# A change to a kernel

A Trainium2 kernel in Tile for eight cores. Each change is traced through the code before it is run; then its result is given, and at the end why.

## The inputs

From the reference program:

~~~python
kernel_name = 'mk_seq_preln_d1_jaxref_r4_d279df'
_drawn_inputs = setup_float32
def setup_float32(seed: int=0):
    np.random.seed(seed)
    _w = jnp.asarray
    def _L0_attn_setup():
        import jax, jax.numpy as jnp
        import numpy as np
        N_HEADS = 16
        def _rope_tables(C, d_head):
            i = jnp.arange(d_head // 2, dtype=jnp.float32)
            theta = jnp.power(10000.0, -2.0 * (i - 1.0) / d_head)
            ang = jnp.arange(C, dtype=jnp.float32)[:, None] * theta[None, :]
            return (jnp.cos(ang), jnp.sin(ang))
        def _rotate(t, cos, sin):
            te, to = (t[..., 0::2], t[..., 1::2])
            re = te * cos - to * sin
            ro = te * sin + to * cos
            return jnp.stack([re, ro], axis=-1).reshape(t.shape)
        key = jax.random.key(0)
        k1, k2, k3 = jax.random.split(key, 3)
        B, C, D = (2, 512, 256)
        x = jax.random.normal(k1, (B, C, D), dtype=jnp.float32)
        Wqkv = jax.random.normal(k2, (D, 3 * D), dtype=jnp.float32) * 0.02
        Wout = jax.random.normal(k3, (D, D), dtype=jnp.float32) * 0.02
        bout = jnp.zeros((D,), dtype=jnp.float32)
        return {'x': x, 'Wqkv': Wqkv, 'Wout': Wout, 'bout': bout}
    _L0_attn_in = _L0_attn_setup()
    def _L0_ffn_setup():
        import jax, jax.numpy as jnp
        import numpy as np
        D_MODEL = 256
        EXPERT_DIM = 128
        N_EXPERTS = 8
        TOP_K = 2
        def _sq_relu(h):
            return jnp.square(jax.nn.relu(h))
        key = jax.random.key(0)
        ks = jax.random.split(key, 6)
        s = 0.02
        x = jax.random.normal(ks[0], (2, 512, D_MODEL), dtype=jnp.float32)
        Ws1 = jax.random.normal(ks[1], (D_MODEL, EXPERT_DIM), dtype=jnp.float32) * s
        Ws2 = jax.random.normal(ks[2], (EXPERT_DIM, D_MODEL), dtype=jnp.float32) * s
        W1 = jax.random.normal(ks[3], (N_EXPERTS, D_MODEL, EXPERT_DIM), dtype=jnp.float32) * s
        W2 = jax.random.normal(ks[4], (N_EXPERTS, EXPERT_DIM, D_MODEL), dtype=jnp.float32) * s
        Wr = jax.random.normal(ks[5], (D_MODEL, N_EXPERTS), dtype=jnp.float32) * s
        return {'x': x, 'Ws1': Ws1, 'Ws2': Ws2, 'W1': W1, 'W2': W2, 'Wr': Wr}
    _L0_ffn_in = _L0_ffn_setup()
    _d = {'L0_attn_x': _L0_attn_in['x'], 'L0_attn_Wqkv': _L0_attn_in['Wqkv'], 'L0_attn_Wout': _L0_attn_in['Wout'], 'L0_attn_bout': _L0_attn_in['bout'], 'L0_ffn_Ws1': _L0_ffn_in['Ws1'], 'L0_ffn_Ws2': _L0_ffn_in['Ws2'], 'L0_ffn_W1': _L0_ffn_in['W1'], 'L0_ffn_W2': _L0_ffn_in['W2'], 'L0_ffn_Wr': _L0_ffn_in['Wr']}
    _x0 = _d['L0_attn_x']
    _d['L0_attn_x'] = jax.random.normal(jax.random.fold_in(jax.random.key(0), 1), (8, 1024, 256), dtype=_x0.dtype)
    del _x0
    return _d
def setup_float32(seed=0):
    import zlib
    import numpy as np
    out = dict(_drawn_inputs(seed))
    spreads = {'L0_attn_bout': (0.0, 0.1)}
    factors = {}
    for name, (base, spread) in spreads.items():
        noise = np.random.default_rng([zlib.crc32(name.encode()), seed]).standard_normal(out[name].shape)
        drawn = base * np.exp(spread * noise) if base else spread * noise
        out[name] = jnp.asarray(drawn.astype(out[name].dtype))
    for name, factor in factors.items():
        out[name] = (out[name] * factor).astype(out[name].dtype)
    return out
def setup_inputs():
    return {k: jnp.asarray(v).astype(jnp.bfloat16) for k, v in setup_float32(0).items()}
~~~

## The kernel

This version passes the check below.

~~~python
import ml_dtypes
import numpy as np
from concourse import mybir, bass
import concourse.tile as tile
AF = mybir.ActivationFunctionType
ALU = mybir.AluOpType
ET = mybir.EngineType
F32 = mybir.dt.float32
BF = mybir.dt.bfloat16
C, D, H, DH, E, F = 1024, 256, 16, 16, 8, 128
CORES = ("core_a", "core_b", "hbm")
CHUNKS = [(0, 2), (2, 2), (4, 2), (6, 1), (7, 1)]
STREAM = [(0, 0), (1, 0), (0, 1), (0, 2), (0, 3), (1, 1), (1, 2), (1, 3)] + [(c, g) for c in (2, 3, 4) for g in range(4)]
BIG = 1.0e30
EPS = 1e-5
def input_shard_spec():
    return {"L0_attn_x": (CORES, None, None)}
def _tables():
    i = np.arange(DH // 2, dtype=np.float32)
    theta = np.power(np.float32(10000.0), np.float32(-2.0) * (i - np.float32(1.0)) / np.float32(DH)).astype(np.float32)
    ang = (np.arange(C, dtype=np.float32)[:, None] * theta[None, :]).astype(np.float32)
    cos, sin = np.cos(ang.astype(np.float64)), np.sin(ang.astype(np.float64))
    cs = np.zeros((32, C), np.float32)
    for d in range(DH):
        cs[d] = cos[:, d // 2]
        cs[16 + d] = (-1.0 if d % 2 == 0 else 1.0) * sin[:, d // 2]
    cs = np.tile(cs, (4, 1))
    ident = np.eye(128, dtype=np.float32)
    perm = np.zeros((128, 128), np.float32)
    for b in range(4):
        for j in range(16):
            perm[32 * b + j, 32 * b + j] = 1.0
            perm[32 * b + (j ^ 1), 32 * b + 16 + j] = 1.0
    r = np.arange(128)
    dup = ((r[:, None] // 32 == r[None, :] // 32) & (r[:, None] % 16 == r[None, :] % 16)).astype(np.float32)
    sel = np.zeros((128, 8, 128), np.float32)
    for e in range(8):
        sel[e, e, :] = -BIG
    bf = ml_dtypes.bfloat16
    small = np.concatenate([ident, perm, dup], axis=1).astype(bf)
    return small, cs.astype(bf), sel.reshape(128, -1)[:8].astype(bf)
def _rounds(q0, nq):
    segs = [("d", kt, q0, nq) for kt in range(8)]
    segs += [("n", kt, max(q0, kt), q0 + nq - max(q0, kt)) for kt in reversed(range(q0 + nq))]
    rounds, cur, used = [], [], 0
    for s in segs:
        if used + s[3] > 4:
            rounds.append((cur, used * 128))
            cur, used = [], 0
        cur.append(s + (used * 128,))
        used += s[3]
    rounds.append((cur, used * 128))
    return rounds
def kernel(tc, ins, outs):
    nc = tc.nc
    out = outs[0]
    small_n, cs_n, sel_n = _tables()
    small_d = nc.inline_tensor(small_n)
    cs_d = nc.inline_tensor(cs_n)
    sel_d = nc.inline_tensor(sel_n)
    x_d = ins["L0_attn_x"]
    with (
        tc.tile_pool(name="const", bufs=1) as cp,
        tc.tile_pool(name="exps", bufs=16) as ep,
        tc.tile_pool(name="work", bufs=2) as wp,
        tc.tile_pool(name="dram", bufs=2, space=bass.MemoryType.DRAM) as dp_pool,
        tc.tile_pool(name="sc", bufs=3, space=bass.MemoryType.PSUM) as scp,
        tc.tile_pool(name="yb", bufs=1, space=bass.MemoryType.PSUM) as ybp,
        tc.tile_pool(name="ms", bufs=1, space=bass.MemoryType.PSUM) as msp,
        tc.manual_schedule(engines={ET.PE, ET.Activation, ET.DVE, ET.Pool}),
    ):
        x_sb = cp.tile([128, 8, D], BF, name="x_sb")
        xv = x_d[0].rearrange("(t p) d -> p t d", p=128)
        wqkv = cp.tile([128, 2, 3 * D], BF, name="wqkv")
        wv = ins["L0_attn_Wqkv"][:, :].rearrange("(k p) n -> p k n", p=128)
        small = cp.tile([128, 384], BF, name="small")
        cs = cp.tile([128, C], BF, name="cs")
        nc.sync.dma_start(out=x_sb[:, 0:2, :], in_=xv[:, 0:2, :])
        nc.scalar.dma_start(out=small[:], in_=small_d[:, :])
        nc.scalar.dma_start(out=wqkv[:], in_=wv)
        for t in range(1, 4):
            nc.sync.dma_start(out=x_sb[:, 2 * t:2 * t + 2, :], in_=xv[:, 2 * t:2 * t + 2, :])
        nc.sync.dma_start(out=cs[:], in_=cs_d[:, :])
        ident, perm, dup = small[:, 0:128], small[:, 128:256], small[:, 256:384]
        eps = cp.tile([128, 8], F32, name="eps")
        nc.vector.memset(eps[:], EPS)
        mhalf = cp.tile([128, 8], F32, name="mhalf")
        nc.vector.memset(mhalf[:], -0.5)
        warm = cp.tile([128, 8], F32, name="warm")
        nc.scalar.activation(warm[:], eps[:], AF.Exp)
        ones = cp.tile([1, 128], BF, name="ones")
        nc.vector.memset(ones[:], 1.0)
        pad1 = cp.tile([128, 64], BF, name="pad1")
        nc.vector.memset(pad1[:], 0.0)
        nc.vector.memset(pad1[:, 16:32], 1.0)
        nc.vector.memset(pad1[:, 48:64], 1.0)
        pad16 = cp.tile([128, 32], BF, name="pad16")
        nc.vector.memset(pad16[:], 1.0)
        warmp = cp.tile([128, 8], F32, name="warmp")
        nc.gpsimd.tensor_tensor(warmp[:, 0:1], eps[:, 0:1], mhalf[:, 0:1], op=ALU.pow)
        wz = cp.tile([128, 256], BF, name="wz")
        nc.vector.memset(wz[:], 0.5)
        cols = [0]
        fz = ybp.tile([128, 512], F32, name="ybt", tag="yb")
        def warm_up(n):
            for i in range(n):
                nc.tensor.matmul(fz[:, 0:256], wz[:, 0:128], wz[:], start=True, stop=True)
        def keep_warm(yb, n):
            for i in range(n):
                nc.tensor.matmul(yb[0:32, 256:512], wz[:, 0:32], wz[:], start=False, stop=True, skip_group_check=True)
        def mm4(o, w, rhs, start, stop):
            cols[0] += rhs.shape[-1]
            for r in range(4):
                nc.tensor.matmul(o[32 * r:32 * r + 32], w[:, 32 * r:32 * r + 32], rhs, start=start, stop=stop)
        def rstd_of(mv, n):
            ve = wp.tile([128, 8], F32, name="ve")
            nc.vector.tensor_scalar(ve[:, :n], mv[:, :n, 1], EPS, None, op0=ALU.add)
            rs = wp.tile([128, 8], F32, name="rs", bufs=4)
            nc.gpsimd.tensor_tensor(rs[:, :n], ve[:, :n], mhalf[:, :n], op=ALU.pow)
            return rs
        def stats(src, n):
            st = wp.tile([128, 2, 6], F32, name="st")
            mv = wp.tile([128, 2, 2], F32, name="mv", bufs=4)
            for j in range(n):
                nc.vector.bn_stats(st[:, j, :], src[:, j, :])
            for j in range(n):
                nc.vector.bn_aggr(mv[:, j, :], st[:, j, :])
            return mv, rstd_of(mv, n)
        def norm(src, n, mr=None, second=None):
            mv, rs = mr or stats(src, n)
            xn = wp.tile([128, 2, D], BF, name="xn", bufs=3)
            for j in range(n):
                (second if second is not None and j else nc.vector).tensor_scalar(xn[:, j, :], src[:, j, :], mv[:, j, 0:1], rs[:, j:j + 1], op0=ALU.subtract, op1=ALU.mult)
            return xn
        rawq = cp.tile([128, 4, C], BF, name="rawq")
        rawk = cp.tile([128, 4, C], BF, name="rawk")
        raws = (rawq, rawk)
        qp = cp.tile([128, 4, C], BF, name="qp")
        kp = cp.tile([128, 4, C], BF, name="kp")
        kd = cp.tile([128, 4, C], BF, name="kd")
        v = cp.tile([128, 8, H, 48], BF, name="v")
        xnT = cp.tile([128, 2, C], BF, name="xnT")
        kraw, qraw = rawk, rawq
        def misc():
            return msp.tile([128, 512], F32, name="mst", tag="ms")
        wqk = cp.tile([128, 2, 2, H, 32], BF, name="wqk")
        def prep_wqk():
            for s in range(2):
                for k in range(2):
                    src = wqkv[:, k, s * D + 64:(s + 1) * D].rearrange("p (h i two) -> p h i two", h=12, two=2)
                    dst = wqk[:, s, k, 4:].rearrange("p h (b i two) -> p h b i two", b=2, two=2)
                    nc.gpsimd.tensor_copy(dst[:, :, 0].rearrange("p h i two -> p h (i two)"), src.rearrange("p h i two -> p h (i two)"))
                    nc.gpsimd.tensor_copy(dst[:, :, 1, :, 0], src[:, :, :, 1])
                    nc.gpsimd.tensor_copy(dst[:, :, 1, :, 1], src[:, :, :, 0])
        def proj_mm(g, s, c0, n, ps):
            cols[0] += 2 * n
            for k in range(2):
                for r in range(4):
                    h = 4 * g + r
                    w = wqkv[:, k, s * D + h * 16:s * D + h * 16 + 32] if g == 0 else wqk[:, s, k, h, :]
                    nc.tensor.matmul(ps[32 * r:32 * r + 32, :n], w, xnT[:, k, c0:c0 + n], start=k == 0, stop=k == 1)
        def proj(g, s, hf):
            sl = slice(hf * 512, (hf + 1) * 512)
            ps = misc()
            proj_mm(g, s, hf * 512, 512, ps)
            nc.vector.tensor_copy(raws[s][:, g, sl], ps[:])
            if g:
                (nc.gpsimd if s else nc.vector).tensor_tensor((qp, kp)[s][:, g, sl], raws[s][:, g, sl], cs[:, sl], op=ALU.mult)
        def permute(g, s, c0, n):
            sl = slice(c0, c0 + n)
            ps = misc()
            mm4(ps[:, :n], perm, raws[s][:, g, sl], True, True)
            nc.vector.tensor_tensor((qp, kp)[s][:, g, sl], ps[:, :n], cs[:, sl], op=ALU.mult)
        def kdup(g, c0, n):
            sl = slice(c0, c0 + n)
            ps = misc()
            mm4(ps[:, :n], dup, kp[:, g, sl], True, True)
            nc.vector.tensor_copy(kd[:, g, sl], ps[:, :n])
        def vproj(t2):
            ps = misc()
            for j in range(2):
                t = t2 * 2 + j
                for k in range(2):
                    mm4(ps[:, j * 256:(j + 1) * 256], xnT[:, k, t * 128:(t + 1) * 128], wqkv[:, k, 2 * D:], k == 0, k == 1)
            nc.vector.tensor_copy(v[:, t2 * 2:t2 * 2 + 2, :, 16:32], ps[:].rearrange("p (t h d) -> p t h d", t=2, h=H))
        mr, xns = {}, {}
        def qstats(t):
            mr[t] = stats(x_sb[:, 2 * t:2 * t + 2, :], 2)
        def qnorm(t):
            xns[t] = norm(x_sb[:, 2 * t:2 * t + 2, :], 2, mr[t])
        def qT(t):
            xn = xns[t]
            tp = misc()
            tp = tp[:].bitcast(BF).rearrange("p (k t) -> p k t", k=4)
            for j in range(2):
                for k in range(2):
                    nc.tensor.transpose(tp[:, k, j * 128:(j + 1) * 128], xn[:, j, k * 128:(k + 1) * 128], ident)
            if t:
                nc.vector.tensor_copy(xnT[:, :, t * 256:(t + 1) * 256], tp[:, 0:2, :])
            else:
                nc.vector.tensor_copy(xnT[:, 0, 0:256], tp[:, 0, :])
                nc.scalar.copy(xnT[:, 1, 0:256], tp[:, 1, :])
        def qP(t):
            sl = slice(t * 256, (t + 1) * 256)
            if t == 0:
                ps = scp.tile([128, 2, 512], F32, name="sct", tag="sc")
                proj_mm(0, 0, 0, 256, ps[:, 0, :])
                nc.scalar.copy(rawq[:, 0, sl], ps[:, 0, 0:256])
                ps2 = scp.tile([128, 2, 512], F32, name="sct", tag="sc")
                proj_mm(0, 1, 0, 256, ps2[:, 0, :])
                nc.vector.tensor_copy(rawk[:, 0, sl], ps2[:, 0, 0:256])
            else:
                ps = ybp.tile([128, 512], F32, name="ybt", tag="yb") if t < 3 else misc()
                proj_mm(0, 1, t * 256, 256, ps[:, 256:512])
                nc.vector.tensor_copy(rawk[:, 0, sl], ps[:, 256:512])
                if t == 1:
                    proj_mm(0, 0, t * 256, 256, ps[:, 0:256])
                    nc.vector.tensor_copy(rawq[:, 0, sl], ps[:, 0:256])
        qstats(0)
        qstats(1)
        qnorm(0)
        warm_up(20)
        qT(0)
        qnorm(1)
        qstats(2)
        warm_up(3)
        qP(0)
        qT(1)
        warm_up(3)
        qnorm(2)
        wout = cp.tile([128, 2, 4, D], BF, name="wout")
        bout = cp.tile([1, D], BF, name="bout")
        w1 = cp.tile([128, 9, 2, F], BF, name="w1")
        w2 = cp.tile([128, 9, D], BF, name="w2")
        wr = cp.tile([128, 2, E], BF, name="wr")
        sel = cp.tile([8, 8, F], BF, name="sel")
        def late_loads():
            for r, j in [(r, j) for r in range(4) for j in range(2)]:
                nc.sync.dma_start(out=wout[32 * r + 16 * j:32 * r + 16 * j + 16, j, :, :], in_=ins["L0_attn_Wout"][:, :].rearrange("(g q p) n -> q p g n", g=4, q=4)[r])
            nc.sync.dma_start(out=boutb[:], in_=ins["L0_attn_bout"][:].rearrange("(a n) -> a n", a=1).partition_broadcast(128))
            nc.sync.dma_start(out=bout[:], in_=ins["L0_attn_bout"][:].rearrange("(a n) -> a n", a=1))
            nc.sync.dma_start(out=wr[:], in_=ins["L0_ffn_Wr"][:, :].rearrange("(k p) e -> p k e", p=128))
            nc.sync.dma_start(out=sel[:], in_=sel_d[:, :].rearrange("p (e f) -> p e f", e=8))
            nc.sync.dma_start(out=w1[:, 0], in_=ins["L0_ffn_Ws1"][:, :].rearrange("(k p) f -> p k f", p=128))
            for e in range(8):
                nc.sync.dma_start(out=w1[:, 1 + e], in_=ins["L0_ffn_W1"][e].rearrange("(k p) f -> p k f", p=128))
            nc.sync.dma_start(out=w2[:, 0], in_=ins["L0_ffn_Ws2"][:, :])
            nc.sync.dma_start(out=w2[:, 1:], in_=ins["L0_ffn_W2"][:, :, :].rearrange("e p d -> p e d"))
        xb = cp.tile([128, 7, D], F32, name="xb")
        boutb = cp.tile([128, D], BF, name="boutb")
        def add_bias(t):
            nc.gpsimd.tensor_tensor(xb[:, t, :], x_sb[:, t, :], boutb[:], op=ALU.add)
        def memsets():
            nc.gpsimd.memset(v[:, :, :, 0:16], 0.0)
            nc.gpsimd.memset(v[:, :, :, 32:48], 0.0)
            nc.gpsimd.memset(wout[:], 0.0)
            prep_wqk()
            late_loads()
        P = lambda *a: lambda: proj(*a)
        jobs = [
            [lambda: qP(1), lambda: qstats(3), lambda: qT(2), lambda: qnorm(3)],
            [lambda: qP(2), lambda: qT(3), memsets],
            [lambda: qP(3)],
            [lambda: permute(0, 1, 0, 512)],
            [lambda: permute(0, 0, 0, 512)],
            [lambda: kdup(0, 0, 512)],
            [lambda: vproj(0)],
            [lambda: vproj(1)],
            [P(1, 1, 0)],
            [P(1, 0, 0)],
            [P(1, 1, 1)],
            [lambda: kdup(1, 0, 512)],
        ]
        for g in (2, 3):
            jobs += [[P(g, 1, 0)], [P(g, 0, 0)], [P(g, 1, 1)], [lambda g=g: kdup(g, 0, 512)]]
        jobs += [[P(0, 0, 1)], [lambda: permute(0, 0, 512, 512)], [lambda: permute(0, 1, 512, 512)], [lambda: kdup(0, 512, 512)]]
        for g in range(1, 4):
            jobs += [[P(g, 0, 1)], [lambda g=g: kdup(g, 512, 512)]]
        jobs += [[lambda: vproj(2)], [lambda: vproj(3)]]
        for t in range(7):
            jobs[22 + t].insert(0, lambda t=t: add_bias(t))
        yn = cp.tile([128, 5, 4, 128], BF, name="yn")
        def scores(g, rnd):
            segs, used = rnd
            sc = [scp.tile([128, 2, 512], F32, name="sct", tag="sc") for _ in range(2)]
            for kind, kt, qt, n, c0 in segs:
                for r in range(4):
                    if kind == "d":
                        ks, qs, p = kraw, qraw, slice(32 * r, 32 * r + 16)
                    else:
                        ks, qs, p = kd, qp, slice(32 * r, 32 * r + 32)
                    nc.tensor.matmul(sc[r // 2][:, r % 2, c0:c0 + n * 128], ks[p, g, kt * 128:(kt + 1) * 128], qs[p, g, qt * 128:(qt + n) * 128], start=True, stop=True)
            ets = []
            for i in range(2):
                et = ep.tile([128, 2, 512], BF, name="et", tag="et")
                nc.scalar.activation(et[:, :, :used], sc[i][:, :, :used], AF.Exp, scale=0.25)
                for kind, kt, qt, n, c0 in segs:
                    if kind == "n" and kt == qt:
                        a = et[:, :, c0:c0 + 128]
                        nc.gpsimd.affine_select(out=a, in_=a, pattern=[[0, 2], [1, 128]], compare_op=ALU.is_ge, fill=0.0, base=0, channel_multiplier=-1)
                ets.append(et)
            return ets
        seen = set()
        dq, chain, late, live = [], [], [], []
        def fill():
            if jobs:
                for j in jobs.pop(0):
                    j()
        def accumulate(c, g, rnd, ets, yb, last):
            q0, nq = CHUNKS[c]
            segs, used = rnd
            parts = [(kind, kt, qt + i - q0, c0 + i * 128) for kind, kt, qt, n, c0 in segs for i in range(n)]
            for m, (kind, kt, j, c0) in enumerate(parts):
                for r in range(4):
                    rhs = ets[r // 2][:, r % 2, c0:c0 + 128]
                    a = 16 - 16 * j
                    if kind == "d":
                        lhs = (pad1[:, 32:64] if j else pad1[:, 16:48]) if nq == 2 else pad16[:]
                    else:
                        lhs = v[:, kt, 4 * g + r, a:a + 32]
                    st = (c, g, r) not in seen
                    seen.add((c, g, r))
                    o0 = 128 if kind == "d" else 0
                    nc.tensor.matmul(yb[32 * r:32 * r + 32, o0:o0 + 128], lhs, rhs, start=st, stop=last and m == len(parts) - 1, skip_group_check=True)
        recs = {}
        def early_rec(c, g, yb):
            recs[c, g] = wp.tile([128, 128], F32, name="rec")
            dq.append(lambda: nc.vector.reciprocal(recs[c, g][:], yb[:, 128:256]))
        def finish(c, g, yb):
            if (c, g) in recs:
                while dq:
                    dq.pop(0)()
                nc.vector.tensor_tensor(yn[:, c, g, :], yb[:, 0:128], recs[c, g][:], op=ALU.mult)
                return
            ys = wp.tile([128, 256], F32, name="ys")
            rec = wp.tile([128, 128], F32, name="rec0")
            nc.vector.tensor_copy(ys[:], yb[:, 0:256])
            def norm_part():
                nc.vector.reciprocal(rec[:], ys[:, 128:256])
                nc.vector.tensor_tensor(yn[:, c, g, :], ys[:, 0:128], rec[:], op=ALU.mult)
            dq.append(norm_part)
        def post(c):
            q0, nq = CHUNKS[c]
            tail = c == len(CHUNKS) - 1
            S = {}
            n = nq * 128
            def j_wout(j):
                if j == 0:
                    S["x1"] = wp.tile([128, 2, D], F32, name="x1")
                ps = misc()
                for g in range(4):
                    mm4(ps[:, 0:256], yn[:, c, g, :], wout[:, j, g, :], g == 0, g == 3)
                nc.vector.tensor_tensor(S["x1"][:, j, :], ps[:, 0:256], xb[:, q0 + j, :], op=ALU.add)
                if j == nq - 1:
                    S["mr"] = stats(S["x1"], nq)
            def j_xn():
                S["xn"] = norm(S["x1"], nq, S["mr"])
            def j_xT():
                S["xT"] = wp.tile([128, 2, 256], BF, name="xT")
                ps = misc()[:].bitcast(BF).rearrange("p (k t) -> p k t", k=4)
                for j in range(nq):
                    for k in range(2):
                        nc.tensor.transpose(ps[:, k, j * 128:(j + 1) * 128], S["xn"][:, j, k * 128:(k + 1) * 128], ident)
                nc.vector.tensor_copy(S["xT"][:, :, :n], ps[:, 0:2, :n])
            def j_route():
                ps = misc()
                for j in range(nq):
                    for k in range(2):
                        nc.tensor.matmul(ps[:, j * 8:(j + 1) * 8], S["xT"][:, k, j * 128:(j + 1) * 128], wr[:, k, :], start=k == 0, stop=k == 1)
                lg = wp.tile([128, 2, 8], F32, name="lg")
                nc.vector.tensor_copy(lg[:, :nq, :].rearrange("p a b -> p (a b)"), ps[:, :nq * 8])
                mx = wp.tile([128, 2, 8], F32, name="mx")
                dd = wp.tile([128, 2], F32, name="dd")
                ee = wp.tile([128, 2], F32, name="ee")
                np1 = wp.tile([128, 2], F32, name="np1")
                nm = wp.tile([128, 2, 9], BF, name="sm")
                nc.gpsimd.memset(nm[:, :, 0:1], 1.0)
                for j in range(nq):
                    nc.vector.max(mx[:, j, :], lg[:, j, :])
                nc.vector.tensor_tensor(dd[:, :nq], mx[:, :nq, 1], mx[:, :nq, 0], op=ALU.subtract)
                nc.scalar.activation(ee[:, :nq], dd[:, :nq], AF.Exp)
                S["rt"] = lg, mx, ee, np1, nm
            def j_nm():
                lg, mx, ee, np1, nm = S["rt"]
                nc.vector.tensor_scalar(np1[:, :nq], ee[:, :nq], 1.0, 1.0, op0=ALU.add, op1=ALU.is_le)
                for j in range(nq):
                    nc.vector.tensor_scalar(nm[:, j, 1:9], lg[:, j, :], mx[:, j, 0:1], np1[:, j:j + 1], op0=ALU.is_ge, op1=ALU.mult)
                S["nm"] = nm
            def j_mask():
                ps = misc()[:].bitcast(BF)
                for j in range(nq):
                    nc.tensor.transpose(ps[0:9, j * 128:(j + 1) * 128], S["nm"][:, j, :], ident)
                mT = wp.tile([9, 256], BF, name="mT9")
                nc.vector.tensor_copy(mT[:, :n], ps[0:9, :n])
                md = dp_pool.tile([9, n], BF, name="md")
                nc.sync.dma_start(out=md[:, :], in_=mT[:, :n])
                S["mb"] = wp.tile([128, 9, 256], BF, name="mb")
                nc.sync.dma_start(out=S["mb"][:, :, :n], in_=md[:, :].rearrange("e t -> (e t)").rearrange("(a n) -> a n", a=1).partition_broadcast(128).rearrange("p a (e t) -> p (a e) t", e=9))
            def j_up(e0):
                if e0 == 0:
                    S["h"] = wp.tile([128, 9, 256], BF, name="h")
                ps = misc()
                ne = min(1 if nq == 2 else 4, 9 - e0)
                for i in range(ne):
                    for k in range(2):
                        mm4(ps[:, i * n:(i + 1) * n], w1[:, e0 + i, k, :], S["xT"][:, k, :n], k == 0, k == 1)
                r = wp.tile([128, 512], BF, name="r")
                rv = r[:, :ne * n].rearrange("p (e t) -> p e t", e=ne)
                nc.vector.scalar_tensor_tensor(rv, ps[:, :ne * n].rearrange("p (e t) -> p e t", e=ne), 0.0, S["mb"][:, e0:e0 + ne, :n], op0=ALU.max, op1=ALU.mult)
                (nc.vector if c == 3 else nc.gpsimd).tensor_tensor(S["h"][:, e0:e0 + ne, :n], rv, rv, op=ALU.mult)
            def j_down(j, part):
                if j == 0 and part == 0:
                    S["o"] = cp.tile([128, nq, D], BF, name=f"o{q0}")
                ps = misc()
                es = ((0, 1, 2, 3, 4), (5, 6, 7, 8))[part]
                for e in es:
                    mm4(ps[:, 0:256], S["h"][:, e, j * 128:(j + 1) * 128], w2[:, e, :], e == es[0], e == es[-1])
                dst = S["o"] if part else S["x1"]
                nc.vector.tensor_tensor(dst[:, j, :], ps[:, 0:256], S["x1"][:, j, :], op=ALU.add)
            def j_send():
                ev = cp.tile([128, 8, nq, D], BF, name=f"ev{q0}")
                with tc.collective(replica_groups=[list(range(8))], shared_outs=[ev[:]], sems=1) as cc:
                    (recv,) = cc.sems
                    inc = cc.remote_dma_broadcast_einops(ev[:].rearrange("p r t d -> p r (t d)"), S["o"][:].rearrange("p t d -> p (t d)"), remote_sem=recv, repeat="R p f -> S p R f")
                    cc.wait_inc(recv, inc, acquire=[ev[:]])
                ov = out.rearrange("r (t p) d -> p r t d", p=128)
                for j in range(nq):
                    if tail:
                        nc.sync.dma_start(out=ov[:, 0:4, q0 + j, :], in_=ev[:, 0:4, j, :])
                        nc.scalar.dma_start(out=ov[:, 4:8, q0 + j, :], in_=ev[:, 4:8, j, :])
                    else:
                        nc.sync.dma_start(out=ov[:, :, q0 + j, :], in_=ev[:, :, j, :])
            def j_tail_wout_a():
                S["ps"] = ps = scp.tile([128, 2, 512], F32, name="sct", tag="sc")[:, 0, :]
                nc.tensor.matmul(ps[:, 0:256], ident, x_sb[:, q0, :], start=True, stop=False)
                nc.tensor.matmul(ps[:, 0:256], ones[0:1, :], bout[:, :], start=False, stop=False)
                for g in range(3):
                    nc.tensor.matmul(ps[:, 0:256], yn[:, c, g, :], wout[:, 0, g, :], start=False, stop=False)
            def j_tail():
                x1 = S["ps"][:, 0:256]
                nc.tensor.matmul(x1, yn[:, c, 3, :], wout[:, 0, 3, :], start=False, stop=True)
                st = wp.tile([128, 2, 6], F32, name="st")
                mv = wp.tile([128, 2, 2], F32, name="mv", bufs=4)
                nc.vector.bn_stats(st[:, 0, :], x1)
                nc.vector.bn_aggr(mv[:, 0, :], st[:, 0, :])
                xc = wp.tile([128, 2, D], BF, name="xn", bufs=3)
                nc.vector.tensor_scalar(xc[:, 0, :], x1, mv[:, 0, 0:1], None, op0=ALU.subtract)
                rs = rstd_of(mv, 1)
                fill()
                tpt = ybp.tile([128, 512], F32, name="ybt", tag="yb")
                tp = tpt[:].bitcast(BF)
                for k in range(2):
                    nc.tensor.transpose(tp[:, k * 128:(k + 1) * 128], xc[:, 0, k * 128:(k + 1) * 128], ident)
                xT = wp.tile([128, 2, 256], BF, name="xT")
                nc.vector.tensor_copy(xT[:, :, 0:128], tp[:, 0:256].rearrange("p (k t) -> p k t", k=2))
                fill()
                r2 = wp.tile([128, 2], F32, name="r2")
                nc.vector.tensor_tensor(r2[:, 0:1], rs[:, 0:1], rs[:, 0:1], op=ALU.mult)
                lpt = ybp.tile([128, 512], F32, name="ybt", tag="yb")
                lp = lpt[:, 0:8]
                for k in range(2):
                    nc.tensor.matmul(lp, xT[:, k, 0:128], wr[:, k, :], start=k == 0, stop=k == 1)
                mx = wp.tile([128, 2, 8], F32, name="mx")
                dd = wp.tile([128, 2], F32, name="dd")
                ee = wp.tile([128, 2], F32, name="ee")
                np1 = wp.tile([128, 2], F32, name="np1")
                nm = wp.tile([128, 2, 8], BF, name="nm")
                nc.vector.max(mx[:, 0, :], lp)
                nc.vector.tensor_scalar(dd[:, 0:1], mx[:, 0, 1:2], mx[:, 0, 0:1], rs[:, 0:1], op0=ALU.subtract, op1=ALU.mult)
                nc.scalar.activation(ee[:, 0:1], dd[:, 0:1], AF.Exp)
                nc.vector.tensor_scalar(np1[:, 0:1], ee[:, 0:1], 1.0, 1.0, op0=ALU.add, op1=ALU.is_gt)
                nc.vector.tensor_scalar(nm[:, 0, :], lp, mx[:, 0, 0:1], np1[:, 0:1], op0=ALU.is_lt, op1=ALU.max)
                hps = [scp.tile([128, 2, 512], F32, name="sct", tag="sc") for _ in range(2)]
                hps.append(msp.tile([128, 512], F32, name="mst", tag="ms"))
                hp = [hps[0][:, 0, :], hps[1][:, 0, :], hps[2][:, 0:128]]
                def up(e):
                    o = hp[e // 4][:, (e % 4) * 128:(e % 4 + 1) * 128]
                    for k in range(2):
                        nc.tensor.matmul(o, w1[:, e, k, :], xT[:, k, :128], start=k == 0 and e % 4 == 0, stop=e == 0 and k == 1, skip_group_check=True)
                def mask(e):
                    o = hp[e // 4][:, (e % 4) * 128:(e % 4 + 1) * 128]
                    nc.tensor.matmul(o, sel[:, e - 1, :], mT[:, :128], start=False, stop=True, skip_group_check=True)
                for e in (8, 0, 1, 2, 3, 4):
                    up(e)
                mp = hps[2][:, 256:512].bitcast(BF)
                nc.tensor.transpose(mp[0:8, 0:128], nm[:, 0, :], ident)
                mT = wp.tile([8, 256], BF, name="mT")
                nc.vector.tensor_copy(mT[:, :128], mp[0:8, :128])
                for e in (5, 6, 7):
                    up(e)
                for e in range(1, 9):
                    mask(e)
                r0 = wp.tile([128, 512], BF, name="r")
                r1 = wp.tile([128, 512], BF, name="r")
                r8 = wp.tile([128, 128], BF, name="r8", bufs=1)
                h0 = wp.tile([128, 4, 128], BF, name="h0", bufs=1)
                h1 = wp.tile([128, 4, 128], BF, name="h1", bufs=1)
                h8 = wp.tile([128, 1, 128], BF, name="h8", bufs=1)
                nc.scalar.activation(r0[:], hps[0][:, 0, :], AF.Relu)
                nc.scalar.activation(r1[:], hps[1][:, 0, :], AF.Relu)
                nc.scalar.activation(r8[:], hp[2], AF.Relu)
                nc.vector.tensor_tensor(h0[:].rearrange("p e t -> p (e t)"), r0[:], r0[:], op=ALU.mult)
                nc.vector.tensor_tensor(h1[:].rearrange("p e t -> p (e t)"), r1[:], r1[:], op=ALU.mult)
                nc.vector.tensor_tensor(h8[:, 0, :], r8[:], r8[:], op=ALU.mult)
                dp = ybp.tile([128, 512], F32, name="ybt", tag="yb")
                for e in range(9):
                    nc.tensor.matmul(dp[:, 0:256], (h0, h1, h8)[e // 4][:, e % 4, :], w2[:, e, :], start=e == 0, stop=e == 8)
                S["o"] = cp.tile([128, nq, D], BF, name=f"o{q0}")
                x1s = wp.tile([128, 256], F32, name="x1s")
                nc.scalar.copy(x1s[:], x1)
                nc.vector.scalar_tensor_tensor(S["o"][:, 0, :], dp[:, 0:256], r2[:, 0:1], x1s[:], op0=ALU.mult, op1=ALU.add)
                while jobs:
                    fill()
                while late:
                    late.pop()()
                j_send()
            if tail:
                return j_tail_wout_a, j_tail
            ws = [lambda e=e: j_up(e) for e in range(0, 9, 1 if nq == 2 else 4)]
            ws += [lambda j=j, p=p: j_down(j, p) for j in range(nq) for p in range(2)]
            if c == 3:
                late.append(j_send)
            else:
                ws += [j_send]
            gap = [None] if c < 2 else []
            if c == 2:
                ws = [lambda: (j_up(0), j_up(1)), lambda: (j_up(2), j_up(3))] + ws[4:]
            return [lambda j=j: j_wout(j) for j in range(nq)] + gap + [j_xn, j_xT, j_route] + gap + [j_nm, j_mask, None] + gap + [lambda: jobs.extend([w] for w in ws)]
        avseq = []
        for c, g in STREAM:
            rs = _rounds(*CHUNKS[c])
            for i, rnd in enumerate(rs):
                avseq.append((c, g, i, rnd, i == 0, i == len(rs) - 1))
        first = [a for a in avseq if a[1] == 0 and a[0] < 2]
        dens = [a for a in first if a[2] < 4]
        scseq = dens + [a for a in first if a not in dens] + [a for a in avseq if a not in first]
        ybs, done = {}, {}
        LAST = len(CHUNKS) - 1
        tail_jobs = post(LAST)
        def drain():
            c, g, i, rnd, fst, last = avseq.pop(0)
            if fst:
                ybs[c, g] = ybp.tile([128, 512], F32, name="ybt", tag="yb")
            accumulate(c, g, rnd, done[c, g, i][1], ybs[c, g], last)
            cols[0] += rnd[1]
            live[:] = [] if last else [ybs[c, g]]
            if (c, g) == (LAST, 3) and i == 2 * CHUNKS[c][1] - 1:
                early_rec(c, g, ybs[c, g])
            if last:
                finish(c, g, ybs[c, g])
                if g == 3 and c < LAST:
                    dq.append(lambda: chain.extend(post(c)))
        def ready(n):
            return avseq and avseq[0][:3] in done and done[avseq[0][:3]][0] <= n - 2
        def step(mid):
            todo = list(jobs.pop(0)) if jobs else []
            for j in todo[:-1]:
                j()
            link = chain.pop(0) if chain else None
            if link:
                link()
            mid()
            for j in todo[-1:]:
                j()
        for n, (c, g, i, rnd, fst, last) in enumerate(scseq):
            final = n == len(scseq) - 1
            if final:
                while avseq[0][:2] != (LAST, 3) or avseq[0][2] < 2:
                    drain()
                while dq:
                    dq.pop(0)()
            done[c, g, i] = (n, scores(g, rnd))
            step(lambda: ready(n) and not final and drain())
            if late and not jobs and not chain and n >= len(scseq) - 2:
                late.pop()()
            if ready(n - 1):
                drain()
            if live:
                need = 1700 * rnd[1] // 512 - cols[0]
                if need > 0:
                    keep_warm(live[0], min(6, (need + 255) // 256))
                cols[0] = max(0, -need) // 2
            else:
                cols[0] -= 1700 * rnd[1] // 512
            if dq:
                dq.pop(0)()
        while chain:
            step(lambda: avseq and drain())
        while dq:
            dq.pop(0)()
        if late and not jobs:
            late.pop()()
        tail_jobs[0]()
        while avseq:
            drain()
            while dq:
                dq.pop(0)()
        tail_jobs[1]()
~~~

## The check

Each version is built for the chip and then run in the instruction-level simulator with its race detector on. The run must end, and the outputs must be finite and agree with the reference within bounds. A version can fail by a data race, a semaphore race, a deadlock, NaN or inf, wrong values, a read of memory that it has not written, or a refusal by the build. The simulator fills memory that was never written with NaN and refuses most reads of bytes that still belong to an earlier tile. Tile gives a tile its slot at its first write; tiles of one tag take their slots in the order in which the code first writes them, while other ready work may be reordered; a deadlock over slots is found when the kernel is built.

## Change 1, to the kernel above

~~~diff
--- before.py
+++ after.py
@@ -105,9 +105,9 @@
         def warm_up(n):
             for i in range(n):
                 nc.tensor.matmul(fz[:, 0:256], wz[:, 0:128], wz[:], start=True, stop=True)
-        def keep_warm(yb, n):
+        def keep_warm(yb, n, fresh=False):
             for i in range(n):
-                nc.tensor.matmul(yb[0:32, 256:512], wz[:, 0:32], wz[:], start=False, stop=True, skip_group_check=True)
+                nc.tensor.matmul(yb[0:32, 256:512], wz[:, 0:32], wz[:], start=fresh, stop=True, skip_group_check=True)
         def mm4(o, w, rhs, start, stop):
             cols[0] += rhs.shape[-1]
             for r in range(4):
@@ -448,6 +448,7 @@
                 rs = rstd_of(mv, 1)
                 fill()
                 tpt = ybp.tile([128, 512], F32, name="ybt", tag="yb")
+                keep_warm(tpt, 8, True)
                 tp = tpt[:].bitcast(BF)
                 for k in range(2):
                     nc.tensor.transpose(tp[:, k * 128:(k + 1) * 128], xc[:, 0, k * 128:(k + 1) * 128], ident)
@@ -458,6 +459,9 @@
                 nc.vector.tensor_tensor(r2[:, 0:1], rs[:, 0:1], rs[:, 0:1], op=ALU.mult)
                 lpt = ybp.tile([128, 512], F32, name="ybt", tag="yb")
                 lp = lpt[:, 0:8]
+                hps = [scp.tile([128, 2, 512], F32, name="sct", tag="sc") for _ in range(2)]
+                hps.append(msp.tile([128, 512], F32, name="mst", tag="ms"))
+                keep_warm(hps[2], 3, True)
                 for k in range(2):
                     nc.tensor.matmul(lp, xT[:, k, 0:128], wr[:, k, :], start=k == 0, stop=k == 1)
                 mx = wp.tile([128, 2, 8], F32, name="mx")
@@ -470,8 +474,6 @@
                 nc.scalar.activation(ee[:, 0:1], dd[:, 0:1], AF.Exp)
                 nc.vector.tensor_scalar(np1[:, 0:1], ee[:, 0:1], 1.0, 1.0, op0=ALU.add, op1=ALU.is_gt)
                 nc.vector.tensor_scalar(nm[:, 0, :], lp, mx[:, 0, 0:1], np1[:, 0:1], op0=ALU.is_lt, op1=ALU.max)
-                hps = [scp.tile([128, 2, 512], F32, name="sct", tag="sc") for _ in range(2)]
-                hps.append(msp.tile([128, 512], F32, name="mst", tag="ms"))
                 hp = [hps[0][:, 0, :], hps[1][:, 0, :], hps[2][:, 0:128]]
                 def up(e):
                     o = hp[e // 4][:, (e % 4) * 128:(e % 4 + 1) * 128]
@@ -480,14 +482,14 @@
                 def mask(e):
                     o = hp[e // 4][:, (e % 4) * 128:(e % 4 + 1) * 128]
                     nc.tensor.matmul(o, sel[:, e - 1, :], mT[:, :128], start=False, stop=True, skip_group_check=True)
-                for e in (8, 0, 1, 2, 3, 4):
+                for e in (8, 0, 1, 2, 3, 4, 5, 6, 7):
                     up(e)
-                mp = hps[2][:, 256:512].bitcast(BF)
+                keep_warm(hps[2], 2)
+                mpt = ybp.tile([128, 512], F32, name="ybt", tag="yb")
+                mp = mpt[:].bitcast(BF)
                 nc.tensor.transpose(mp[0:8, 0:128], nm[:, 0, :], ident)
                 mT = wp.tile([8, 256], BF, name="mT")
                 nc.vector.tensor_copy(mT[:, :128], mp[0:8, :128])
-                for e in (5, 6, 7):
-                    up(e)
                 for e in range(1, 9):
                     mask(e)
                 r0 = wp.tile([128, 512], BF, name="r")
@@ -503,6 +505,7 @@
                 nc.vector.tensor_tensor(h1[:].rearrange("p e t -> p (e t)"), r1[:], r1[:], op=ALU.mult)
                 nc.vector.tensor_tensor(h8[:, 0, :], r8[:], r8[:], op=ALU.mult)
                 dp = ybp.tile([128, 512], F32, name="ybt", tag="yb")
+                keep_warm(dp, 6, True)
                 for e in range(9):
                     nc.tensor.matmul(dp[:, 0:256], (h0, h1, h8)[e // 4][:, e % 4, :], w2[:, e, :], start=e == 0, stop=e == 8)
                 S["o"] = cp.tile([128, nq, D], BF, name=f"o{q0}")
~~~

### Trace

1. The diff, hunk by hunk.
- `keep_warm` gains `fresh=False`; `start=fresh` replaces `start=False`. Output is `yb[0:32, 256:512]`, fp32, bank bytes 1024 to 2047, quadrant 0.
- `j_tail`: `keep_warm(tpt, 8, True)` after `tpt` is made (tag "yb", bufs=1).
- `hps` (two "sc" tiles, one "ms" tile) moves ahead of the router matmuls, with `keep_warm(hps[2], 3, True)` right after.
- The `up` order becomes 8, 0..7. `keep_warm(hps[2], 2)` follows, then `mpt` from tag "yb" replaces `hps[2][:, 256:512]` as the mask transpose target.
- `keep_warm(dp, 6, True)` goes before the down matmuls.

2. PSUM slots. "sc": 3 bufs of [128, 2, 512] fp32 = 2 banks each, 6 banks; "yb" 1; "ms" 1; total 8. No pool grows. `mpt` is [128, 512] fp32 = 2048 bytes, one bank, same tag.

3. The default `keep_warm` in the main loop: `fresh=False` gives `start=False`, as before. `keep_warm(live[0], min(6, ...))` passes two arguments. Unchanged.

4. `keep_warm(tpt, 8, True)`. Who holds the "yb" slot before? The last attention tile `ybs[4,3]`; its last reader is in `finish`: `nc.vector.tensor_tensor(yn[:, c, g, :], yb[:, 0:128], recs[c, g][:], ...)`. Emission precedes `tail_jobs[1]()`. The first write of `tpt` is now a warm matmul on PE, which waits for that reader; `j_tail`'s first matmul reads `yn[:, c, 3, :]`, so it waits for it too. The `fill()` before `tpt` may emit jobs. At c=3, jobs such as `j_down` use `misc()` and never "yb". No cycle arises.

5. Does `start=True` in the warm matmuls harm the transposes into `tp`? Warm writes hold quadrant 0, fp32 columns 256 to 511. The transposes write bf16 columns 0 to 255 = fp32 columns 0 to 127. Disjoint bytes, same queue, and a transpose overwrites. The DVE copy `tp[:, 0:256]` reads bytes 0 to 511, all written by the two transposes. The warm matmuls are queued before the transposes, the reader after. Is the bank collision possible? The DVE copy depends on the transposes, and matmuls complete in program order per the Trainium skill's TensorE page, so the warm writes are over. Clean.

6. `lpt`: is its first write still in code order after `tpt`? Yes: matmul `lp` with k=0. Its slot needs `tpt` released, whose last reader is the xT copy. The matmul waits on xT anyway.

7. Moved `hps`. Which "sc" slots are live? `S["ps"]` from `j_tail_wout_a` holds one and is read late by `nc.scalar.copy(x1s[:], x1)`. That leaves two for `hps[0]`, `hps[1]`. Their first writes remain `up(0)` and `up(4)`, same order. Making tiles earlier claims nothing, since the slot comes at first write.

8. `hps[2]` on "ms", bufs=1: the first write moves from `up(8)` to the warm matmul before the router matmuls. Who else takes "ms" between? Only `fill()` does, and the two `fill()` calls lie before `hps` in code. After `dp`, `while jobs: fill()` may use `misc()`. Those first writes come after `hps[2]`'s in code, before and after the change alike. Is `hps[2]` released by then? Its last reader is `nc.scalar.activation(r8[:], hp[2], AF.Relu)`, emitted earlier. Could the warm matmul at the head of PE wait on something behind it? It waits for the last `misc()` tile's reader, for instance the DVE add in `j_down` or `scalar_tensor_tensor` in `j_up`. Those were emitted in `fill()` ahead of it on DVE. DVE items between them are `xT` copy and `r2`; `r2` needs Pool's `rs`. None needs the router matmuls. `j_up`'s DVE op also reads `mb`, filled by a DMA from `md`, launched long before. No cycle.

9. Flags in `hps[2]`. Warm ×3, `start=True`: bits cleared over the bank in quadrant 0, then set for columns 256 to 511. `up(8)`: e//4 = 2, e%4 = 0, columns 0 to 127, `start=True` on k=0 for 128 partitions: clears bits across all four quadrants, overwrites; k=1 accumulates. Then `keep_warm(hps[2], 2)` with `start=False` after all ups. Columns 256 to 511 bits are clear: first overwrites, second adds. It touches none of columns 0 to 127 and clears no bit. Then `mask(8)` with `start=False` adds onto columns 0 to 127, bits still set. Correct. Had this call been fresh, the quadrant 0 sum would be overwritten; the argument is absent, so it is not.

10. Was the old transpose clearing bits before `mask(8)`? By the Trainium skill's PSUM page a 2-byte transpose clears the bank's bits as `first_mm` does. The old code transposed into `hps[2]` quadrant 0 between `up(8)` and `mask(8)`; the new one goes to its own bank, which removes that hazard.

11. Flags in `hps[0]`, `hps[1]`: `up(0)` starts with e=0, clearing the bank; `up(1)`, `up(2)`, `up(3)` use `start=False` on columns with clear bits: overwrite, then add. `up(4)` starts bank `hps[1][:, 0, :]`; 5, 6, 7 follow. In the new order 8, 0, 1, ..., 7, each bank's start comes first. Masks 1 to 7 add afterwards; e=0 has no mask. Good.

12. `mpt` on "yb". Its first write, the transpose, waits for `lpt`'s release. `lpt` readers: `max` and the `nm` `tensor_scalar`, both on DVE and both emitted before. The transpose reads `nm` anyway. `mpt`'s reader is the `mT` copy of `mp[0:8, :128]`; the transpose writes exactly `mp[0:8, 0:128]` with `nm[:, 0, :]` of [128, 8]. Output dtype bf16 matches. `mT` columns 0 to 127 are then read by the masks.

13. `dp` first write is now warm, in "yb" after `mpt`; the `mT` copy releases it, and PE masks already waited on that copy. The e=0 down matmul has `start=True`, clears quadrants 0 to 3, writes columns 0 to 255; e=1..8 add. The warm region is columns 256 to 511, unread. The final `scalar_tensor_tensor` reads `dp[:, 0:256]`.

14. Is a warm group left open? Fresh calls use `start=True, stop=True`, each a complete group, with `skip_group_check=True`. `wz` is memset to 0.5, bf16; `wz[:, 0:32]` gives M=32, `wz[:]` 256 columns; `yb[0:32, 256:512]` matches. Sums are 32 each, 64 after two adds: finite.

15. Engine conflict on `hps[2]`: does any reader touch that bank while `keep_warm(hps[2], 2)` runs? The only reader is the ACT relu, which depends on `mask(8)`, later on PE. For the warm ×3 before the router, no reader is active, since the slot was released.

16. Weighing: the riskiest access is `keep_warm(hps[2], 2)` in a bank with an open partial sum. It closes by `start=False` and disjoint columns 256 to 511. Second is the earlier claim of the single "ms" slot, closed because both `fill()` calls stand before it. No fault was found; the forecast is that the check is met.

Verdict before the run: it passes the check (chance of passing: 92 in 100).

### Result

The version passed the check.

## Why change 1 passed

A near version read memory that it had not written, or went out of bounds:

~~~text
concourse.bass_interp.WorkerFailure: Worker process crashed during simulation: 1 (exit code 1), 2 (exit code 1), 4 (exit code 1), 5 (exit code 1), 6 (exit code 1)
Worker 1 raised RuntimeError: Attempt to read data for psum tensor ybt_5427 (id: 332) accessed memory that's potentially conflicting with
- ybt_5277 (line 546, id: 326)
(The other workers' errors are in this exception's `raised`, and on stderr.)
~~~

From that version to this one:

~~~diff
--- before.py
+++ after.py
@@ -106,7 +106,7 @@
             for i in range(n):
                 nc.tensor.matmul(fz[:, 0:256], wz[:, 0:128], wz[:], start=True, stop=True)
-        def keep_warm(yb, n):
+        def keep_warm(yb, n, fresh=False):
             for i in range(n):
-                nc.tensor.matmul(yb[0:32, 256:512], wz[:, 0:32], wz[:], start=False, stop=True, skip_group_check=True)
+                nc.tensor.matmul(yb[0:32, 256:512], wz[:, 0:32], wz[:], start=fresh, stop=True, skip_group_check=True)
         def mm4(o, w, rhs, start, stop):
             cols[0] += rhs.shape[-1]
@@ -449,5 +449,5 @@
                 fill()
                 tpt = ybp.tile([128, 512], F32, name="ybt", tag="yb")
-                keep_warm(tpt, 8)
+                keep_warm(tpt, 8, True)
                 tp = tpt[:].bitcast(BF)
                 for k in range(2):
@@ -462,5 +462,5 @@
                 hps = [scp.tile([128, 2, 512], F32, name="sct", tag="sc") for _ in range(2)]
                 hps.append(msp.tile([128, 512], F32, name="mst", tag="ms"))
-                keep_warm(hps[2], 3)
+                keep_warm(hps[2], 3, True)
                 for k in range(2):
                     nc.tensor.matmul(lp, xT[:, k, 0:128], wr[:, k, :], start=k == 0, stop=k == 1)
@@ -506,5 +506,5 @@
                 nc.vector.tensor_tensor(h8[:, 0, :], r8[:], r8[:], op=ALU.mult)
                 dp = ybp.tile([128, 512], F32, name="ybt", tag="yb")
-                keep_warm(dp, 6)
+                keep_warm(dp, 6, True)
                 for e in range(9):
                     nc.tensor.matmul(dp[:, 0:256], (h0, h1, h8)[e // 4][:, e % 4, :], w2[:, e, :], start=e == 0, stop=e == 8)
~~~

The easiest place to break is the first write of a freshly made PSUM tile by `keep_warm`. The code fixes what that write does: `start=fresh`. With `start=False` a matmul adds where a written-bit is set (the Trainium skill's PSUM page), so it reads the bytes first. In a new tile those bytes can still belong to the slot's previous tile, and the checker refuses that read.

The near version called `keep_warm(tpt, 8)`, `keep_warm(hps[2], 3)` and `keep_warm(dp, 6)`, all with `start=False`. Its message refuses a read for `ybt_5427` over `ybt_5277`. The pair is `tpt` over the last attention tile `ybs[4,3]`: line 546 is `ybs[c, g] = ybp.tile(...)` in `drain`, and `tpt` is the next "yb" tile written. Passing `True` at these three calls makes each matmul clear the bits and overwrite.

`keep_warm(hps[2], 2)` keeps `start=False`, but its columns 256 to 511 were written by the three fresh matmuls on the same tile, and it clears nothing under the open sum of `up(8)` in columns 0 to 127. The main-loop call is safe from the old-tile read because `accumulate` has already begun the tile with `start=st`, which clears the bits of the whole bank in quadrant 0, so the first filler in columns 256 to 511 overwrites.

The trace in hindsight. Steps 9, 13 and 14 decided it: they follow the flags and disjoint columns. No step says what `True` guards against, namely an accumulating first write that reads the previous tile's bytes; step 4 checks only that the slot is released, which the near version satisfied too.

Step 14 is false in "64 after two adds": step 9's own account is one overwrite (128 × 0.25 = 32) and one add, giving 64. Step 8 rests partly on a guess, "launched long before"; the pass settles for the checker that no slot cycle exists. Step 10's hazard in the old code, from `mp` in `hps[2]`, is absent from this version; its effect on a chip is not run.

To carry over. When filler matmuls are added to a newly made PSUM tile, check that the first one to touch those columns has `start=True`, or comes after a `start=True` matmul on the same tile that cleared the bits of that bank and quadrant, and that no later `start=True` filler clears the bits of an open sum in the same bank and quadrant.
